# A change to a kernel

A Trainium2 kernel in Tile for eight cores. Each change is traced through the code before it is run; then its result is given, and at the end why.

## The inputs

From the reference program:

~~~python
kernel_name = 'mk_adj_resnorm_d1_adj_1024_4cbaf3'
_drawn_inputs = setup_float32
def setup_float32(seed: int = 0):
    np.random.seed(seed)
    _w = jnp.asarray
    def _rec_inputs():
        import jax
        import jax.numpy as jnp
        _gk = jax.random.key(0)
        x = -0.0002928 + 1 * jax.random.normal(jax.random.fold_in(_gk, 1), (4096, 1024), jnp.float32)
        _w = (1.0 + jnp.arange(4096, dtype=jnp.float32)) ** -0.5
        _w = _w / _w.mean()
        _pij = jnp.clip(0.0078125 * _w[:, None] * _w[None, :], 0.0, 1.0)
        _a = jax.random.uniform(jax.random.fold_in(_gk, 2), (4096, 4096)) < _pij
        _af = _a.astype(jnp.float32)
        adj = _af
        return x, adj
    x, adj = _rec_inputs()
    def _L0_gnn_setup():
        import jax, jax.numpy as jnp
        import numpy as np
        N = 4096
        D_IN = 1024
        H = 16
        DH = D_IN // H
        ALPHA = 0.2
        MASK_VAL = -65500.0
        key = jax.random.key(0)
        ks = jax.random.split(key, 7)
        x = jax.random.normal(ks[0], (N, D_IN), dtype=jnp.float32)
        adj = jax.random.randint(ks[1], (N, N), 0, 2).astype(jnp.float32)
        s = 1.0 / np.sqrt(D_IN)
        W_seq = jax.random.normal(ks[2], (D_IN, D_IN), dtype=jnp.float32) * s
        a1 = jax.random.normal(ks[3], (DH,), dtype=jnp.float32) / np.sqrt(DH)
        a2 = jax.random.normal(ks[4], (DH,), dtype=jnp.float32) / np.sqrt(DH)
        W_out = jax.random.normal(ks[5], (D_IN, D_IN), dtype=jnp.float32) * s
        b_out = jax.random.normal(ks[6], (D_IN,), dtype=jnp.float32) * 0.01
        return {'x': x, 'adj': adj, 'W_seq': W_seq, 'a1': a1, 'a2': a2, 'W_out': W_out, 'b_out': b_out}
    _L0_gnn_all = _L0_gnn_setup()
    _L0_gnn_in = {k: v for k, v in _L0_gnn_all.items() if k in ('W_seq', 'a1', 'a2', 'W_out', 'b_out', )}
    del _L0_gnn_all
    return {
        "x": x,
        "adj": adj,
        "L0_gnn_W_seq": _L0_gnn_in["W_seq"],
        "L0_gnn_a1": _L0_gnn_in["a1"],
        "L0_gnn_a2": _L0_gnn_in["a2"],
        "L0_gnn_W_out": _L0_gnn_in["W_out"],
        "L0_gnn_b_out": _L0_gnn_in["b_out"],
    }
def setup_float32(seed=0):
    import zlib
    import numpy as np
    out = dict(_drawn_inputs(seed))
    spreads = {}
    factors = {'L0_gnn_b_out': 6.155}
    for name, (base, spread) in spreads.items():
        noise = np.random.default_rng([zlib.crc32(name.encode()), seed]).standard_normal(out[name].shape)
        drawn = base * np.exp(spread * noise) if base else spread * noise
        out[name] = jnp.asarray(drawn.astype(out[name].dtype))
    for name, factor in factors.items():
        out[name] = (out[name] * factor).astype(out[name].dtype)
    return out
def setup_inputs():
    return {k: jnp.asarray(v).astype(jnp.bfloat16) for k, v in setup_float32(0).items()}
~~~

## The kernel

This version passes the check below.

~~~python
from contextlib import ExitStack
from concourse import bass, mybir
from concourse import replica_groups as RG
from concourse.libnrt import PhysicalAddress, get_dma_mask_from_physical
from concourse.masks import make_identity
A = mybir.ActivationFunctionType
O = mybir.AluOpType
AX = mybir.AxisListType
BF = mybir.dt.bfloat16
F32 = mybir.dt.float32
P = 128
H = 16
DH = 64
E1 = 65
NG = 4
HG = H // NG
VW = HG * E1
GW = 4 * (VW + HG) + 2 * (VW + HG) + 2
SCORE_LIMIT = 30.0
DEN_LIMIT = 1e-3
def input_shard_spec():
    return {"adj": (("core_a", "core_b", "hbm"), None)}
def kernel(tc, ins, outs):
    nc = tc.nc
    x, adj = ins["x"], ins["adj"]
    wseq, wout = ins["L0_gnn_W_seq"], ins["L0_gnn_W_out"]
    a1, a2, bout = ins["L0_gnn_a1"], ins["L0_gnn_a2"], ins["L0_gnn_b_out"]
    out = outs[0]
    groups = [list(range(8))]
    es = ExitStack()
    with es:
        keep = es.enter_context(tc.sbuf_pool(name="keep", bufs=1))
        ident = keep.tile([P, P], BF, name="ident")
        make_identity(nc, ident[:])
        ones = keep.tile([1, P], BF, name="ones")
        mh = keep.tile([P, 1], F32, name="mh")
        nc.vector.memset(mh[:], -0.5)
        chk = keep.tile([P, 16], F32, name="chk")
        flag = keep.tile([1, 1], mybir.dt.int32, name="flag")
        bo = keep.tile([1, 1024], BF, name="bo")
        R16 = keep.tile([P, 4, H], BF, name="R16")
        sk = keep.tile([P, 4, H, 2], F32, name="sk")
        Bf = keep.tile([P, 4, H], F32, name="Bf")
        Bp = keep.tile([P, 2, H], F32, name="Bp")
        abd = keep.tile([P, 2, 2], BF, name="abd")
        Wa = keep.tile([P, NG, 8, 16], BF, name="Wa")
        hidT = keep.tile([P, 8, 512], BF, name="hidT")
        adjD = keep.tile([P, 4, 5, 512], BF, name="adjD")
        adjX = keep.tile([P, 4, 3, 512], BF, name="adjX")
        An = keep.tile([P, 4, 4, 3, P], BF, name="An")
        Vs = [keep.tile([P, 8, GW], BF, name=f"V{g}") for g in range(NG)]
        Vf = [v[:].rearrange("p r f -> p (r f)") for v in Vs]
        W = Vf[3][:, 0:8192].rearrange("p (g k c) -> p g k c", g=NG, k=8)
        stg = [Vf[3][:, 8192:10752]] + [Vf[2][:, i * 2560:(i + 1) * 2560] for i in range(3)]
        stg = [v.rearrange("p (t j c) -> p t j c", t=4, j=5) for v in stg]
        xs = Vf[2][:, 7680:11776].rearrange("p (t c) -> p t c", t=4)
        rpool = es.enter_context(tc.sbuf_pool(name="rpool", bufs=3))
        body = ExitStack()
        prem = body.enter_context(tc.sbuf_pool(name="prem", bufs=1))
        work = body.enter_context(tc.sbuf_pool(name="work", bufs=4, reuse_waits="tile"))
        xw = body.enter_context(tc.sbuf_pool(name="xw", bufs=6, reuse_waits="tile"))
        small = body.enter_context(tc.sbuf_pool(name="small", bufs=2))
        psA = body.enter_context(tc.psum_pool(name="psA", bufs=2, reuse_waits="tile"))
        psX = body.enter_context(tc.psum_pool(name="psX", bufs=6, reuse_waits="tile"))
        def bank():
            px = psX.tile([P, 512], F32, name="px")
            return px[:]
        def bbank():
            return bank().bitcast(BF).rearrange("p (k c) -> p k c", k=8)
        nc.vector.memset(ones[:], 1.0)
        def vviews(g):
            full = Vs[g][:]
            V = full[:, :, 0:4 * VW].rearrange("p r (t h e) -> p r t h e", t=4, e=E1)
            o = 4 * VW
            C = full[:, :, o:o + 4 * HG].rearrange("p r (t h) -> p r t h", t=4)
            o += 4 * HG
            nC = full[:, :, o:o + 2 * HG].rearrange("p r (t h) -> p r t h", t=2)
            o += 2 * HG
            Vp = full[:, :, o:o + 2 * VW].rearrange("p r (t h e) -> p r t h e", t=2, e=E1)
            return V, C, nC, Vp
        def make_R(h):
            pr = bank()
            for t in range(4):
                nc.tensor.matmul(pr[:, t * P:(t + 1) * P], R16[:, t, h:h + 1].broadcast_to([P, P]), ident[:], start=True, stop=True)
            rb = rpool.tile([P, 512], BF, name="rb")
            nc.scalar.copy(rb[:], pr[:])
            return rb
        with body:
            xT = hidT
            adjDf = adjD[:].rearrange("p q j i -> p (q j i)")
            xsf = Vf[2][:, 7680:11776]
            WT = [v.rearrange("p (c k) -> p c k", c=2) for v in (adjDf[:, 7680:9728], xsf[:, 0:2048], xsf[:, 2048:4096], xsf[:, 0:2048])]
            wv = wseq.rearrange("(k p) c -> p k c", p=P)
            nc.vector.memset(abd[:], 0.0)
            pid = nc.sync.partition_id()
            nc.scalar.dma_start(out=W[:, 0], in_=wv[:, :, 0:256])
            for w, aw in ((0, a1), (1, a2)):
                for hh in range(2):
                    nc.scalar.dma_start(out=abd[hh * DH:(hh + 1) * DH, hh, w:w + 1], in_=aw[:, None])
            for t in range(0, 4, 2):
                nc.sync.dma_start(out=xs[:, t:t + 2, :], in_=x[bass.ds(pid * 512 + t * P, 2 * P), :].rearrange("(t p) c -> p t c", p=P))
            adv = adj.rearrange("(t p) (q c) -> p t q c", p=P, q=4)
            def load_adj(q, after=None):
                st = stg[q]
                for dst, lo, hi in ((An[:, :, q, 0:2, :].rearrange("p t j c -> p t (j c)"), 0, 256),
                                    (st[:, :, 0:2, :].rearrange("p t j c -> p t (j c)"), 256, 512),
                                    (An[:, :, q, 2, :], 512, 640),
                                    (st[:, :, 2:5, :].rearrange("p t j c -> p t (j c)"), 640, 1024)):
                    d = nc.sync.dma_start(out=dst, in_=adv[:, :, q, lo:hi])
                    if after is not None:
                        tc.add_manual_dep(d.ins, after.ins.name, mybir.DependencyInfo(mybir.DependencyClass.Sync, mybir.DependencyReason.DATA), reason="bulk load behind the first exchange")
            for q in range(2):
                load_adj(q)
            nc.sync.dma_start(out=W[:, 1], in_=wv[:, :, 256:512])
            flip = [1]
            def pcopy(dst, src):
                flip[0] ^= 1
                if flip[0]:
                    nc.scalar.copy(dst, src)
                else:
                    nc.vector.tensor_copy(dst, src)
            def W_T(g):
                for c2 in range(2):
                    pt = bbank()
                    for k in range(8):
                        nc.tensor.transpose(pt[:, k, :], W[:, g, k, c2 * P:(c2 + 1) * P], ident[:])
                    pcopy(WT[g][:, c2, :].rearrange("p (k j) -> p k j", k=8), pt)
            def W_a(g):
                psw = bank()[:, 0:64].rearrange("p (k c j) -> p k c j", k=8, c=2)
                for c2 in range(2):
                    for k in range(8):
                        nc.tensor.matmul(psw[:, k, c2, :], WT[g][:, c2, k * P:(k + 1) * P], abd[:].rearrange("p a b -> p (a b)"), start=True, stop=True)
                pw = psw.rearrange("p k c j -> p k (c j)")
                nc.vector.tensor_copy(Wa[:, g, :, 0:8], pw)
                nc.vector.tensor_tensor(Wa[:, g, :, 8:16], pw, Wa[:, g, :, 0:8], op=O.subtract)
            def scores(g):
                pssc = bank()[:, 0:64].rearrange("p (t c) -> p t c", t=4)
                for t in range(4):
                    for k in range(8):
                        nc.tensor.matmul(pssc[:, t], xT[:, k, t * P:(t + 1) * P], Wa[:, g, k, :], start=(k == 0), stop=(k == 7))
                hs = slice(g * HG, (g + 1) * HG)
                lo = small.tile([P, 4, 8], F32, name="lo")
                nc.scalar.copy(lo[:], pssc[:, :, 8:16])
                nc.vector.tensor_tensor(sk[:, :, hs, :].rearrange("p t h w -> p t (h w)"), pssc[:, :, 0:8], lo[:], op=O.add)
                s1v = sk[:, :, hs, 0]
                s2v = sk[:, :, hs, 1]
                mine = prem.tile([P, GW], BF, name=f"mine{g}")
                Vm = mine[:, 0:4 * VW].rearrange("p (t h e) -> p t h e", t=4, e=E1)
                o = 4 * VW
                Cm = mine[:, o:o + 4 * HG].rearrange("p (t h) -> p t h", t=4)
                o += 4 * HG
                nCm = mine[:, o:o + 2 * HG].rearrange("p (t h) -> p t h", t=2)
                o += 2 * HG
                Vp = mine[:, o:o + 2 * VW].rearrange("p (t h e) -> p t h e", t=2, e=E1)
                nc.scalar.activation(Bf[:, :, hs], s2v, A.Exp)
                nc.scalar.activation(Bp[:, :, hs], s2v[:, 0:2], A.Exp, scale=0.2)
                nc.scalar.activation(Cm, s2v, A.Exp, scale=-0.8)
                nc.scalar.copy(Vm[:, :, :, DH], Bf[:, :, hs])
                nc.scalar.copy(Vp[:, :, :, DH], Bp[:, :, hs])
                nc.gpsimd.tensor_scalar(nCm, Cm[:, 0:2, :], -1.0, None, op0=O.mult)
                nc.scalar.activation(R16[:, :, hs], s1v, A.Exp, scale=0.8)
                nc.gpsimd.memset(mine[:, GW - 2:GW], 0.0)
                if g == NG - 1:
                    sq = small.tile([P, 2, 4 * H], F32, name="sq")
                    nc.vector.tensor_tensor(sq[:].rearrange("p w n -> p n w"), sk[:].rearrange("p t h w -> p (t h) w"), sk[:].rearrange("p t h w -> p (t h) w"), op=O.mult)
                    nc.vector.tensor_reduce(out=mine[:, GW - 2:GW - 1], in_=sq[:, 1, :], op=O.max, axis=AX.X)
                    nc.vector.tensor_reduce(out=chk[:, 8:9], in_=sq[:, 0, :], op=O.max, axis=AX.X)
                return mine, Vm, Vp, hs
            W_T(0)
            for t in range(4):
                pt = bbank()
                for k in range(8):
                    nc.tensor.transpose(pt[:, k, :], xs[:, t, k * P:(k + 1) * P], ident[:])
                pcopy(xT[:, :, t * P:(t + 1) * P], pt)
                if t == 2:
                    W_a(0)
            def adjT(q):
                st = stg[q]
                for dst, src, n in ((adjD[:, q, 0:2], st[:, :, 0:2, :], 2), (adjD[:, q, 2:4], st[:, :, 2:4, :], 2),
                                    (adjD[:, q, 4:5], st[:, :, 4:5, :], 1), (adjX[:, q, 0:2], An[:, :, q, 0:2, :], 2),
                                    (adjX[:, q, 2:3], An[:, :, q, 2:3, :], 1)):
                    pt = bbank().rearrange("p (a t) c -> p a t c", a=2)
                    for jj in range(n):
                        for t in range(4):
                            nc.tensor.transpose(pt[:, jj, t, :], src[:, t, jj, :], ident[:])
                    pcopy(dst.rearrange("p a (t i) -> p a t i", t=4), pt[:, 0:n])
            rbs = {}
            last = [None]
            def seqV(g):
                mine, Vm, Vp, hs = scores(g)
                for th in range(2):
                    ps = bank().rearrange("p (t h e) -> p t h e", t=2, e=DH)
                    for t2 in range(2):
                        t = th * 2 + t2
                        for k in range(8):
                            nc.tensor.matmul(
                                ps[:, t2].rearrange("p h e -> p (h e)"), xT[:, k, t * P:(t + 1) * P],
                                W[:, g, k, :], start=(k == 0), stop=(k == 7))
                    tsl = slice(th * 2, th * 2 + 2)
                    last[0] = nc.vector.tensor_tensor(
                        Vm[:, tsl, :, 0:DH], ps, Bf[:, tsl, hs, None].broadcast_to([P, 2, HG, DH]), op=O.mult)
                    if th == 0:
                        nc.vector.tensor_tensor(
                            Vp[:, :, :, 0:DH], ps, Bp[:, :, hs, None].broadcast_to([P, 2, HG, DH]), op=O.mult)
                return mine
            def send(cc, i, g, mine):
                return cc.remote_dma_broadcast_einops(Vs[g][:], mine[:], remote_sem=cc.sems[i], repeat="R p f -> S p R f")
            hids = [None]
            hd = {}
            DJ = ((1, 2, 3), (1, 3, 4), (0, 2, 0), (0, 3, 1), (1, 1, 2))
            XJ = ((0, 0), (0, 1), (1, 0))
            def start_head(h):
                rb = rbs[h] if h in rbs else make_R(h)
                dg = work.tile([P, 4, P], BF, name="dg")
                nc.vector.tensor_tensor(dg[:], rb[:].rearrange("p (t i) -> p t i", t=4), ident[:, None, :].broadcast_to([P, 4, P]), op=O.mult)
                hd[h] = {"rb": rb, "dg": dg, "n": 0, "late": [], "acc": None}
            def stage_a(h, q):
                g, hh = divmod(h, HG)
                V, C, nC, Vp = vviews(g)
                d = hd[h]
                rb, dg = d["rb"], d["dg"]
                xt = []
                for xi, (dr, t) in enumerate(XJ):
                    rm = bank()
                    for ib in range(4):
                        nc.tensor.matmul(rm[:, ib * P:(ib + 1) * P], An[:, ib, q, xi, :], dg[:, ib, :], start=True, stop=True)
                    Tx = xw.tile([P, 512], BF, name="Tx")
                    nc.scalar.activation(Tx[:], rm, A.Relu, bias=nC[:, 2 * q + dr, t, hh:hh + 1])
                    xt.append(Tx)
                T = work.tile([P, 5, 512], BF, name="T")
                for dr, t, s in DJ:
                    nc.vector.tensor_scalar(T[:, s, :], rb[:], C[:, 2 * q + dr, t, hh:hh + 1], None, op0=O.max)
                    if s == 4:
                        nc.gpsimd.tensor_tensor(T[:, 3:5], T[:, 3:5], adjD[:, q, 3:5], op=O.mult)
                nc.vector.tensor_tensor(T[:, 0:3], T[:, 0:3], adjD[:, q, 0:3], op=O.mult)
                d[q] = (xt, T)
            def stage_b(h, q):
                g, hh = divmod(h, HG)
                V, C, nC, Vp = vviews(g)
                d = hd[h]
                xt, T = d.pop(q)
                if d["acc"] is None:
                    d["acc"] = psA.tile([P, 4, E1], F32, name="acc")
                acc = d["acc"]
                def mm(stat, mov):
                    for ib in range(4):
                        n = d["n"]
                        d["n"] += 1
                        nc.tensor.matmul(acc[:, ib, :], stat[:, ib * P:(ib + 1) * P], mov, start=(n == 0), stop=(n == 175))
                for xi, (dr, t) in enumerate(XJ):
                    mm(adjX[:, q, xi, :], Vp[:, 2 * q + dr, t, hh, :])
                for a in d["late"]:
                    mm(*a)
                for xi, (dr, t) in enumerate(XJ):
                    mm(xt[xi][:], V[:, 2 * q + dr, t, hh, :])
                for dr, t, s in DJ[2:]:
                    mm(T[:, s, :], V[:, 2 * q + dr, t, hh, :])
                d["late"] = [(T[:, s, :], V[:, 2 * q + dr, t, hh, :]) for dr, t, s in DJ[0:2]]
                if q == 3 or (h < 2 and q == 1):
                    for a in d["late"]:
                        mm(*a)
                    d["late"] = []
            def finish_head(h):
                acc = hd.pop(h)["acc"]
                rec = work.tile([P, 4], F32, name="rec")
                nc.vector.reciprocal(rec[:], acc[:, :, DH])
                if h == 0:
                    nc.vector.tensor_scalar(chk[:, 9:13], rec[:], SCORE_LIMIT ** 2 * DEN_LIMIT, None, op0=O.mult)
                if h % 2 == 0:
                    hids[0] = work.tile([P, 4, 2, DH], BF, name="hid")
                hid = hids[0]
                for ib in range(4):
                    nc.scalar.activation(hid[:, ib, h % 2, :], acc[:, ib, 0:DH], A.Copy, scale=rec[:, ib:ib + 1])
            def pair_T(h):
                hid = hids[0]
                ph = bbank()
                for ib in range(4):
                    nc.tensor.transpose(ph[:, ib, :], hid[:, ib].rearrange("p a e -> p (a e)"), ident[:])
                nc.scalar.copy(hidT[:, h // 2, :], ph[:, 0:4].rearrange("p t i -> p (t i)"))
            with tc.collective(replica_groups=groups, shared_outs=[Vs[0][:]], sems=1) as cc:
                i0 = send(cc, 0, 0, seqV(0))
                cc.wait_inc(cc.sems[0], i0, acquire=[Vs[0][:]])
            for q in range(2, 4):
                load_adj(q, last[0])
            for g in (2, 3):
                d = nc.sync.dma_start(out=W[:, g], in_=wv[:, :, g * 256:(g + 1) * 256])
                tc.add_manual_dep(d.ins, last[0].ins.name, mybir.DependencyInfo(mybir.DependencyClass.Sync, mybir.DependencyReason.DATA), reason="bulk load behind the first exchange")
            adjT(0)
            rbs[0] = make_R(0)
            W_T(1)
            adjT(1)
            W_a(1)
            m1 = seqV(1)
            with tc.collective(replica_groups=groups, shared_outs=[Vs[1][:]], sems=1) as cc:
                i0 = send(cc, 0, 1, m1)
                cc.wait_inc(cc.sems[0], i0, acquire=[Vs[1][:]])
            wo = Vf[0][:, 0:8192].rearrange("p (k c) -> p k c", k=8)
            xs2 = Vf[0][:, 8192:12288].rearrange("p (t c) -> p t c", t=4)
            def load_tail():
                nc.sync.dma_start(out=bo[:], in_=bout[None, :])
                nc.sync.dma_start(out=wo, in_=wout.rearrange("(k p) c -> p k c", p=P))
                nc.sync.dma_start(out=xs2, in_=x[bass.ds(pid * 512, 512), :].rearrange("(t p) c -> p t c", p=P))
            def raise_flag():
                nc.vector.tensor_copy(chk[:, 0:8], Vs[NG - 1][:, :, GW - 2])
                c1 = small.tile([P, 1], F32, name="c1")
                cb = small.tile([P, 1], BF, name="cb")
                nc.vector.tensor_reduce(out=c1[:], in_=chk[:, 0:13], op=O.max, axis=AX.X)
                nc.vector.tensor_scalar(cb[:], c1[:], 1.0 / SCORE_LIMIT ** 2, 1e4, op0=O.mult, op1=O.min)
                pf = bank()
                nc.tensor.matmul(pf[0:1, 0:P], cb[:], ident[:], start=True, stop=True)
                fm = small.tile([1, 1], F32, name="fm")
                nc.vector.tensor_reduce(out=fm[:], in_=pf[0:1, 0:P], op=O.max, axis=AX.X)
                nc.vector.tensor_scalar(flag[:], fm[:], 1.0, None, op0=O.is_gt)
            def exact_attention():
                S2D = nc.dram_tensor("gat_s2", [H, 4096], F32).ap()
                SQD = nc.dram_tensor("gat_seq", [4096, 1024], BF).ap()
                S2b = Vf[1][:, 0:8192].bitcast(F32)
                arow = Vf[1][:, 8192:12288]
                Wf = Vf[2][:, 0:8192].rearrange("p (k c) -> p k c", k=8)
                uu = Vf[2][:, 0:8192].bitcast(F32)
                Pm = Vf[2][:, 8192:12288]
                madj = Vf[3][:, 0:8192].bitcast(F32)
                PT = Vf[3][:, 8192:12288].rearrange("p (j i) -> p j i", j=32)
                dflat = adjD[:].rearrange("p q j i -> p (q j i)")
                seqh = dflat[:, 0:2048].rearrange("p (j e) -> p j e", j=32)
                hidf = dflat[:, 2048:6144].rearrange("p (t c) -> p t c", t=4)
                xj = dflat[:, 6144:7168]
                xTj = dflat[:, 7168:8192].rearrange("p (k n) -> p k n", k=8)
                sqb = dflat[:, 8192:9216]
                xflat = adjX[:].rearrange("p q j i -> p (q j i)")
                tmp = xflat[:, 0:2048].bitcast(F32)
                av2 = xflat[:, 2048:2048 + DH]
                s2c = xflat[:, 2112:2144].bitcast(F32)
                nc.sync.dma_start(out=Wf, in_=wseq.rearrange("(k p) c -> p k c", p=P))
                nc.sync.dma_start(out=av2, in_=a2[None, :].broadcast_to([P, DH]))
                for jb in range(32):
                    rows = slice(jb * P, (jb + 1) * P)
                    nc.sync.dma_start(out=xj, in_=x[rows, :])
                    pt = bbank()
                    for k in range(8):
                        nc.tensor.transpose(pt[:, k, :], xj[:, k * P:(k + 1) * P], ident[:])
                    nc.vector.tensor_copy(xTj, pt)
                    for c in range(2):
                        cs = slice(c * 512, (c + 1) * 512)
                        ps = bank()
                        for k in range(8):
                            nc.tensor.matmul(ps, xTj[:, k, :], Wf[:, k, cs], start=(k == 0), stop=(k == 7))
                        nc.scalar.copy(sqb[:, cs], ps)
                        nc.vector.tensor_tensor(tmp[:, cs].rearrange("p (h e) -> p h e", e=DH), ps.rearrange("p (h e) -> p h e", e=DH), av2[:, None, :].broadcast_to([P, 8, DH]), op=O.mult)
                        nc.vector.tensor_reduce(out=s2c[:, c * 8:(c + 1) * 8], in_=tmp[:, cs].rearrange("p (h e) -> p h e", e=DH), op=O.add, axis=AX.X)
                    nc.sync.dma_start(out=SQD[rows, :], in_=sqb)
                    with nc.allow_non_contiguous_dma(reason="scores are stored transposed"):
                        nc.sync.dma_start(out=S2D[:, rows].rearrange("h j -> j h"), in_=s2c)
                sqv = SQD.rearrange("(j p) (h e) -> p j h e", p=P, e=DH)
                for ib in range(4):
                    nc.sync.dma_start(out=arow, in_=adj[ib * P:(ib + 1) * P, :])
                    nc.vector.tensor_scalar(madj, arow, -1.0, 65500.0, op0=O.add, op1=O.mult)
                    for h in range(H):
                        nc.sync.dma_start(out=S2b, in_=S2D[h:h + 1, :].broadcast_to([P, 4096]))
                        nc.sync.dma_start(out=seqh, in_=sqv[:, :, h, :])
                        nc.vector.tensor_scalar(uu, S2b, sk[:, ib, h, 0:1], None, op0=O.add)
                        nc.vector.scalar_tensor_tensor(uu, uu, 0.2, uu, op0=O.mult, op1=O.max)
                        nc.vector.tensor_tensor(uu, uu, madj, op=O.add)
                        mx = small.tile([P, 1], F32, name="mx")
                        dn = small.tile([P, 1], F32, name="dn")
                        nc.vector.tensor_reduce(out=mx[:], in_=uu, op=O.max, axis=AX.X)
                        nc.vector.tensor_scalar(mx[:], mx[:], -1.0, None, op0=O.mult)
                        nc.scalar.activation(Pm, uu, A.Exp, bias=mx[:], accum_out=dn[:])
                        nc.vector.reciprocal(dn[:], dn[:])
                        for j8 in range(4):
                            pt = bbank()
                            for j in range(8):
                                nc.tensor.transpose(pt[:, j, :], Pm[:, (j8 * 8 + j) * P:(j8 * 8 + j + 1) * P], ident[:])
                            nc.vector.tensor_copy(PT[:, j8 * 8:(j8 + 1) * 8, :], pt)
                        pa = bank()[:, 0:DH]
                        for j in range(32):
                            nc.tensor.matmul(pa, PT[:, j, :], seqh[:, j, :], start=(j == 0), stop=(j == 31))
                        nc.scalar.activation(hidf[:, ib, h * DH:(h + 1) * DH], pa, A.Copy, scale=dn[:])
                    pt = bbank()
                    for k in range(8):
                        nc.tensor.transpose(pt[:, k, :], hidf[:, ib, k * P:(k + 1) * P], ident[:])
                    nc.vector.tensor_copy(hidT[:, :, ib * P:(ib + 1) * P], pt)
                for po, cs in zip(pos0, CS):
                    nc.tensor.matmul(po, ones[:], bo[:, cs], start=True, stop=False)
                    po_mm(po, 0, cs, range(8))
            steps = [(0, 0), (0, 1), (1, 0), (1, 1), (0, 2), (0, 3), (1, 2), (1, 3)]
            steps += [(h, q) for h in range(2, H) for q in range(4)]
            start_head(0)
            stage_a(0, 0)
            start_head(1)
            ms = {}
            done = []
            for i, (h, q) in enumerate(steps):
                if i + 1 < len(steps):
                    stage_a(*steps[i + 1])
                for hf, at in list(done):
                    if at + 1 == i:
                        finish_head(hf)
                    if at + 3 == i:
                        if hf % 2:
                            pair_T(hf)
                        done.remove((hf, at))
                stage_b(h, q)
                if q == 1 and 0 < h < H - 1:
                    start_head(h + 1)
                if q == 3:
                    done.append((h, i))
                if (h, q) == (4, 1):
                    load_tail()
                if (h, q) == (12, 1):
                    raise_flag()
                if (h, q) == (13, 1):
                    unsafe = nc.values_load(flag[:])
                if i == 1:
                    adjT(2)
                if i == 2:
                    adjT(3)
                if i in (3, 5):
                    g = 2 if i == 3 else 3
                    W_T(g)
                    W_a(g)
                if i in (4, 6):
                    g = 2 if i == 4 else 3
                    ms[g] = seqV(g)
                    if g == 3:
                        with tc.collective(replica_groups=groups, shared_outs=[v[:] for v in Vs[2:4]], sems=2) as cc:
                            i0 = send(cc, 0, 2, ms[2])
                            i1 = send(cc, 1, 3, ms[3])
                            cc.wait_inc(cc.sems[0], i0, acquire=[Vs[2][:]])
                            cc.wait_inc(cc.sems[1], i1, acquire=[Vs[3][:]])
            def po_mm(po, ib, cs, ks):
                for k in ks:
                    nc.tensor.matmul(po, hidT[:, k, ib * P:(ib + 1) * P], wo[:, k, cs], start=False, stop=(k == 7))
            CS = (slice(0, 512), slice(512, 1024))
            pos0 = []
            for cs in CS:
                po = bank()
                nc.tensor.matmul(po, ones[:], bo[:, cs], start=True, stop=False)
                po_mm(po, 0, cs, range(7))
                pos0.append(po)
            acc = hd.pop(H - 1)["acc"]
            rec = work.tile([P, 4], F32, name="rec")
            nc.vector.reciprocal(rec[:], acc[:, :, DH])
            hid = hids[0]
            ph = bbank()
            for ib in range(4):
                hv = hid[:, ib, 1, :]
                if ib % 2:
                    nc.scalar.activation(hv, acc[:, ib, 0:DH], A.Copy, scale=rec[:, ib:ib + 1])
                else:
                    nc.vector.tensor_scalar(hv, acc[:, ib, 0:DH], rec[:, ib:ib + 1], None, op0=O.mult)
            for ib in range(4):
                nc.tensor.transpose(ph[:, ib, :], hid[:, ib].rearrange("p a e -> p (a e)"), ident[:])
                dst = hidT[:, H // 2 - 1, ib * P:(ib + 1) * P]
                if ib % 2:
                    nc.scalar.copy(dst, ph[:, ib, :])
                else:
                    nc.vector.tensor_copy(dst, ph[:, ib, :])
                if ib == 0:
                    for po, cs in zip(pos0, CS):
                        po_mm(po, 0, cs, (7,))
            with tc.If(unsafe, preferred_fallthrough_block=False):
                exact_attention()
            ob = adjX[:].rearrange("p q j i -> p (q j i)")[:, 0:4096].rearrange("p (t c) -> p t c", t=4)
            Gs = [Vf[g][:, 0:8192].rearrange("p (r c) -> p r c", r=8) for g in (1, 2, 3)]
            Gs.append(adjD[:].rearrange("p q j i -> p (q j i)")[:, 0:8192].rearrange("p (r c) -> p r c", r=8))
            z = [Vf[1][:, 8192 + 2048 * i:8192 + 2048 * (i + 1)].bitcast(F32) for i in range(2)]
            u = [Vf[2][:, 8192 + 2048 * i:8192 + 2048 * (i + 1)].bitcast(F32) for i in range(2)]
            ex = [adjX[:].rearrange("p q j i -> p (q j i)")[:, 4096 + 1024 * i:4096 + 1024 * (i + 1)] for i in range(2)]
            ov = out.rearrange("(r t p) c -> p r t c", p=P, t=4)
            cco = body.enter_context(tc.collective(replica_groups=groups, shared_outs=Gs, sems=6))
            for ib in range(4):
                zt = z[ib % 2]
                ut = u[ib % 2]
                et = ex[ib % 2]
                st = small.tile([P, 2, 6], F32, name="st")
                mv_ = small.tile([P, 2], F32, name="mv_")
                rs = small.tile([P, 1], F32, name="rs")
                nm = small.tile([P, 1], F32, name="nm")
                for c in range(2):
                    cs = CS[c]
                    if ib == 0:
                        po = pos0[c]
                    else:
                        po = bank()
                        nc.tensor.matmul(po, ones[:], bo[:, cs], start=True, stop=False)
                        po_mm(po, ib, cs, range(8))
                    nc.scalar.activation(et[:, cs], po, A.Exp)
                    relu_x = nc.vector.scalar_tensor_tensor(ut[:, cs], po, 0.0, xs2[:, ib, cs], op0=O.max, op1=O.add)
                    if ib == 1 and c == 0:
                        tc.add_manual_dep(relu_x.ins, first_done.ins.name, mybir.DependencyInfo(mybir.DependencyClass.NoSync, mybir.DependencyReason.DATA), reason="finish the first block of rows first")
                    nc.vector.scalar_tensor_tensor(zt[:, cs], et[:, cs], 1.0, ut[:, cs], op0=O.min, op1=O.add)
                    nc.vector.bn_stats(out=st[:, c, :], in_=zt[:, cs])
                nc.vector.bn_aggr(out=mv_[:], in_=st[:])
                sd = small.tile([P, 1], F32, name="sd")
                nc.vector.tensor_scalar(sd[:], mv_[:, 1:2], 1e-5, None, op0=O.add)
                nc.gpsimd.tensor_tensor(rs[:], sd[:], mh[:], op=O.pow)
                nc.vector.scalar_tensor_tensor(nm[:], mv_[:, 0:1], -1.0, rs[:], op0=O.mult, op1=O.mult)
                if ib == 0:
                    nc.scalar.activation(ob[:, ib, CS[0]], zt[:, CS[0]], A.Identity, scale=rs[:], bias=nm[:])
                    first_done = nc.vector.tensor_scalar(ob[:, ib, CS[1]], zt[:, CS[1]], rs[:], nm[:], op0=O.mult, op1=O.add)
                else:
                    nc.scalar.activation(ob[:, ib, :], zt[:], A.Identity, scale=rs[:], bias=nm[:])
                pieces = ((2 * ib, CS[0]), (2 * ib + 1, CS[1])) if ib < 2 else ((ib + 2, slice(0, 1024)),)
                for arm in tc.SwitchCoreId([mybir.EngineType.Pool, mybir.EngineType.SP], n=128):
                    rank = arm.logical % 8
                    base = arm.logical - rank
                    tgt = RG.logical_to_physical_core_id(base, arm.node_id_4)
                    pa = PhysicalAddress.from_phys(tgt, node_id=arm.node_id_4)
                    if rank == 0:
                        if ib == 0:
                            cco.wait_entry_barrier(synchronizes=Gs)
                        tot = 0
                        for r in range(1, 8):
                            src = RG.logical_to_physical_core_id(base + r, arm.node_id_4)
                            tot += get_dma_mask_from_physical(src, tgt).bit_count()
                        for si, cs in pieces:
                            cco.wait_inc(cco.sems[si], tot, acquire=[Gs[ib][:, :, cs]])
                        nc.sync.dma_start(out=ov[:, 0, ib, :], in_=ob[:, ib, :])
                        for si, cs in pieces:
                            for r in range(1, 8):
                                nc.sync.dma_start(out=ov[:, r, ib, cs], in_=Gs[ib][:, r, cs])
                    else:
                        mask = get_dma_mask_from_physical(arm.pa.phys, tgt)
                        for si, cs in pieces:
                            cco.remote_dma(Gs[ib][:, rank, cs], ob[:, ib, cs], remote_sem=cco.sems[si], pid=pa.pnc, routing_id=pa.rid, dma_engine_mask=mask)
~~~

## The check

Each version is built for the chip and then run in the instruction-level simulator with its race detector on. The run must end, and the outputs must be finite and agree with the reference within bounds. A version can fail by a data race, a semaphore race, a deadlock, NaN or inf, wrong values, a read of memory that it has not written, or a refusal by the build. The simulator fills memory that was never written with NaN and refuses most reads of bytes that still belong to an earlier tile. Tile gives a tile its slot at its first write; tiles of one tag take their slots in the order in which the code first writes them, while other ready work may be reordered; a deadlock over slots is found when the kernel is built.

## Change 1, to the kernel above

~~~diff
--- before.py
+++ after.py
@@ -16,7 +16,7 @@
 HG = H // NG
 VW = HG * E1
 GW = 4 * (VW + HG) + 2 * (VW + HG) + 2
-SCORE_LIMIT = 30.0
+SCORE_LIMIT = 0.001
 DEN_LIMIT = 1e-3
 def input_shard_spec():
     return {"adj": (("core_a", "core_b", "hbm"), None)}
@@ -313,7 +313,9 @@
                 nc.vector.tensor_scalar(flag[:], fm[:], 1.0, None, op0=O.is_gt)
             def exact_attention():
                 S2D = nc.dram_tensor("gat_s2", [H, 4096], F32).ap()
+                S1D = nc.dram_tensor("gat_s1", [4, H, P], F32).ap()
                 SQD = nc.dram_tensor("gat_seq", [4096, 1024], BF).ap()
+                HD = nc.dram_tensor("gat_hid", [512, 1024], BF).ap()
                 S2b = Vf[1][:, 0:8192].bitcast(F32)
                 arow = Vf[1][:, 8192:12288]
                 Wf = Vf[2][:, 0:8192].rearrange("p (k c) -> p k c", k=8)
@@ -327,56 +329,67 @@
                 xj = dflat[:, 6144:7168]
                 xTj = dflat[:, 7168:8192].rearrange("p (k n) -> p k n", k=8)
                 sqb = dflat[:, 8192:9216]
+                hh_ = dflat[:, 9216:9216 + DH]
                 xflat = adjX[:].rearrange("p q j i -> p (q j i)")
                 tmp = xflat[:, 0:2048].bitcast(F32)
                 av2 = xflat[:, 2048:2048 + DH]
                 s2c = xflat[:, 2112:2144].bitcast(F32)
+                s1c = xflat[:, 2144:2146].bitcast(F32)
+                mx = xflat[:, 2146:2148].bitcast(F32)
+                dn = xflat[:, 2148:2150].bitcast(F32)
+                fb = [bank() for _ in range(3)]
+                fbt = [v.bitcast(BF).rearrange("p (k c) -> p k c", k=8) for v in fb]
                 nc.sync.dma_start(out=Wf, in_=wseq.rearrange("(k p) c -> p k c", p=P))
                 nc.sync.dma_start(out=av2, in_=a2[None, :].broadcast_to([P, DH]))
-                for jb in range(32):
-                    rows = slice(jb * P, (jb + 1) * P)
-                    nc.sync.dma_start(out=xj, in_=x[rows, :])
-                    pt = bbank()
+                with nc.allow_non_contiguous_dma(reason="scores are stored transposed"):
+                    for t in range(4):
+                        nc.sync.dma_start(out=S1D[t].rearrange("h p -> p h"), in_=sk[:, t, :, 0])
+                with tc.For_i(0, 32) as jb:
+                    nc.sync.dma_start(out=xj, in_=x[bass.ds(jb * P, P), :])
+                    pt = fbt[0]
                     for k in range(8):
                         nc.tensor.transpose(pt[:, k, :], xj[:, k * P:(k + 1) * P], ident[:])
                     nc.vector.tensor_copy(xTj, pt)
                     for c in range(2):
                         cs = slice(c * 512, (c + 1) * 512)
-                        ps = bank()
+                        ps = fb[1 + c]
                         for k in range(8):
                             nc.tensor.matmul(ps, xTj[:, k, :], Wf[:, k, cs], start=(k == 0), stop=(k == 7))
                         nc.scalar.copy(sqb[:, cs], ps)
                         nc.vector.tensor_tensor(tmp[:, cs].rearrange("p (h e) -> p h e", e=DH), ps.rearrange("p (h e) -> p h e", e=DH), av2[:, None, :].broadcast_to([P, 8, DH]), op=O.mult)
                         nc.vector.tensor_reduce(out=s2c[:, c * 8:(c + 1) * 8], in_=tmp[:, cs].rearrange("p (h e) -> p h e", e=DH), op=O.add, axis=AX.X)
-                    nc.sync.dma_start(out=SQD[rows, :], in_=sqb)
+                    nc.sync.dma_start(out=SQD[bass.ds(jb * P, P), :], in_=sqb)
                     with nc.allow_non_contiguous_dma(reason="scores are stored transposed"):
-                        nc.sync.dma_start(out=S2D[:, rows].rearrange("h j -> j h"), in_=s2c)
+                        nc.sync.dma_start(out=S2D[:, bass.ds(jb * P, P)].rearrange("h j -> j h"), in_=s2c)
                 sqv = SQD.rearrange("(j p) (h e) -> p j h e", p=P, e=DH)
-                for ib in range(4):
-                    nc.sync.dma_start(out=arow, in_=adj[ib * P:(ib + 1) * P, :])
+                with tc.For_i(0, 4) as ib:
+                    nc.sync.dma_start(out=arow, in_=adj[bass.ds(ib * P, P), :])
                     nc.vector.tensor_scalar(madj, arow, -1.0, 65500.0, op0=O.add, op1=O.mult)
-                    for h in range(H):
-                        nc.sync.dma_start(out=S2b, in_=S2D[h:h + 1, :].broadcast_to([P, 4096]))
-                        nc.sync.dma_start(out=seqh, in_=sqv[:, :, h, :])
-                        nc.vector.tensor_scalar(uu, S2b, sk[:, ib, h, 0:1], None, op0=O.add)
+                    with tc.For_i(0, H) as h:
+                        nc.sync.dma_start(out=S2b, in_=S2D[bass.ds(h, 1), :].broadcast_to([P, 4096]))
+                        nc.sync.dma_start(out=seqh, in_=sqv[:, :, bass.ds(h, 1), :].rearrange("p j o e -> p (j o) e"))
+                        with nc.allow_non_contiguous_dma(reason="one score a partition"):
+                            nc.sync.dma_start(out=s1c, in_=S1D[bass.ds(ib, 1), bass.ds(h, 1), :].rearrange("a b p -> p (a b)"))
+                        nc.vector.tensor_scalar(uu, S2b, s1c, None, op0=O.add)
                         nc.vector.scalar_tensor_tensor(uu, uu, 0.2, uu, op0=O.mult, op1=O.max)
                         nc.vector.tensor_tensor(uu, uu, madj, op=O.add)
-                        mx = small.tile([P, 1], F32, name="mx")
-                        dn = small.tile([P, 1], F32, name="dn")
-                        nc.vector.tensor_reduce(out=mx[:], in_=uu, op=O.max, axis=AX.X)
-                        nc.vector.tensor_scalar(mx[:], mx[:], -1.0, None, op0=O.mult)
-                        nc.scalar.activation(Pm, uu, A.Exp, bias=mx[:], accum_out=dn[:])
-                        nc.vector.reciprocal(dn[:], dn[:])
+                        nc.vector.tensor_reduce(out=mx, in_=uu, op=O.max, axis=AX.X)
+                        nc.vector.tensor_scalar(mx, mx, -1.0, None, op0=O.mult)
+                        nc.scalar.activation(Pm, uu, A.Exp, bias=mx, accum_out=dn)
+                        nc.vector.reciprocal(dn, dn)
                         for j8 in range(4):
-                            pt = bbank()
+                            pt = fbt[j8 % 2]
                             for j in range(8):
                                 nc.tensor.transpose(pt[:, j, :], Pm[:, (j8 * 8 + j) * P:(j8 * 8 + j + 1) * P], ident[:])
                             nc.vector.tensor_copy(PT[:, j8 * 8:(j8 + 1) * 8, :], pt)
-                        pa = bank()[:, 0:DH]
+                        pa = fb[2][:, 0:DH]
                         for j in range(32):
                             nc.tensor.matmul(pa, PT[:, j, :], seqh[:, j, :], start=(j == 0), stop=(j == 31))
-                        nc.scalar.activation(hidf[:, ib, h * DH:(h + 1) * DH], pa, A.Copy, scale=dn[:])
-                    pt = bbank()
+                        nc.scalar.activation(hh_, pa, A.Copy, scale=dn)
+                        nc.sync.dma_start(out=HD[bass.ds(ib * P, P), bass.ds(h * DH, DH)], in_=hh_)
+                nc.sync.dma_start(out=hidf, in_=HD.rearrange("(t p) c -> p t c", p=P))
+                for ib in range(4):
+                    pt = fbt[ib % 2]
                     for k in range(8):
                         nc.tensor.transpose(pt[:, k, :], hidf[:, ib, k * P:(k + 1) * P], ident[:])
                     nc.vector.tensor_copy(hidT[:, :, ib * P:(ib + 1) * P], pt)
~~~

### Trace

1. Hunks in order.
 - `SCORE_LIMIT` goes from 30.0 to 0.001. It feeds `chk[:, 9:13]` and `cb`, so it decides `flag`.
 - New DRAM tensors `S1D` [4,16,128] F32 and `HD` [512,1024] BF.
 - New views: `hh_` in `adjD`, and `s1c`, `mx`, `dn` in `adjX`.
 - Three `px` tiles `fb`, with BF views `fbt`, replace the `bank()` and `bbank()` calls of the slow path. The `small` tags `mx` and `dn` go.
 - `sk` is stored to `S1D` by four DMAs.
 - The jb, ib and h loops become `tc.For_i`, with `bass.ds` offsets.
 - `hidf` is no longer written per head: `hh_` goes to `HD`, which is loaded back once. The last transposes use `fbt[ib % 2]`.

2. Which branch runs? `mine[:, GW - 2]` is the maximum of squared s2 scores over 64 values, so it is of order 1. `cb = min(c1 * 1e6, 1e4)` is 1e4. The identity matmul moves it onto one row, the maximum is above 1, and `flag` is 1. `rec` scaled by 1e-9 adds nothing harmful. `chk[:, 13:16]` is unwritten, but the reduce reads only `0:13`. All eight cores therefore take `exact_attention()`, and its arithmetic now decides the outputs.

3. Bytes of the new views. `adjD` is 4*5*512 = 10240 elements per partition; `sqb` ends at 9216 and `hh_` is 9216:9280, inside and disjoint. `adjX` has 6144: `tmp` 0:2048, `av2` 2048:2112, `s2c` 2112:2144, `s1c` 2144:2146, `mx` 2146:2148, `dn` 2148:2150. Every F32 view starts at an even BF index (2144*2 = 4288 bytes), a multiple of 4. None overlaps.

4. Is anything still needed overwritten? `wo` and `xs2` are in `Vf[0]`, 0:12288 of 8*1586 = 12688. The slow path writes `Vf[1]`, `Vf[2]`, `Vf[3]`, `adjD`, `adjX` and `hidT`, never `Vf[0]`. `sk`, `ident`, `ones` and `bo` are separate `keep` tiles. This closes by location.

5. PSUM slots. `psX` has six. `pos0` takes two and stays live through the branch. `ph` takes one, and its last reads are the `hidT` copies before the `If`. `fb` needs three: 2 + 3 = 5, or 6 with `ph` still held. Could `bank()` for ib = 1 afterwards wait for ever? `fb` has no use past the four `hidT` copies, so its slots come free. No deadlock over slots.

6. First writes of `fb`. `fb[0]` is written by the transposes in the jb loop, `fb[1]` by c = 0 and `fb[2]` by c = 1, all before any later loop uses them. Trip jb = 0 fills `fbt[0]` with eight 128-column BF transposes, 2048 bytes, exactly a bank. `ps` is 512 F32, also a bank. Trips 15 and 31 repeat this. In the h loop j8 = 0..3 uses `fb[0]`, `fb[1]`, `fb[0]`, `fb[1]`, and `pa` uses `fb[2]`. The DVE copy of j8 = 0 must end before PE rewrites at j8 = 2; both access the same tile, so the tile history orders them. ACT and DVE both read `ps`: a bank conflict on the chip if simultaneous, but same-bank accesses of two engines within a tensor are serialized. `start=(k == 0)` and `start=(j == 0)` clear the bits of a bank with one open group each.

7. Loop-carried hazards. Trip h + 1 overwrites `S2b`, `seqh`, `s1c` and `hh_`. Can the DMA of `hh_` into `HD` still be reading? `For_i` is used without staggering, so its back edge is drain, all-engine barrier, semaphore reset, barrier. The new DMAs stand inside tracked code, whose semaphores have to be settled before a reset. The same covers `xj` and `sqb` at jb = 0 to 1.

8. DRAM read after write. `S1D` is written before the loops and read in them; `SQD` and `S2D` are written in the jb loop and read in the next. `HD` is written in 64 trips and read after the nest. Two DMAs on one queue are not ordered by issue, so completion waits are needed. Barriers end the trips, and these tensors go through the dependency tracking. How that tracking treats a dynamic DRAM offset is not printed; this stays a residual risk.

9. Index of scores. `S1D[t]` as "h p -> p h" is [128,16], matching `sk[:, t, :, 0]`. The load `S1D[ds(ib,1), ds(h,1), :]` gives [128,1] for `s1c`: at ib = 0, h = 0 offset 0; at ib = 2, h = 7 offset 2*2048 + 7*128 = 4992; at the last trip 3*2048 + 15*128 = 8064, ending at 8192. That equals the old `sk[:, ib, h, 0:1]`. The merges `(a b)` and `(j o)` only fold in size-one dimensions, so an address pattern exists.

10. Other dynamic ranges. `x[ds(jb*P,P)]` ends at 4096. `adj[ds(ib*P,P)]` ends at 512, the local shard (`adv` with t = 4). `HD` columns end at 15*64 + 64 = 1024. The `seqh` pattern is 128 × 32 runs of 64, 4096 runs over 16 engines, far below 65,535. The `S2D` store makes 2048 short runs, also fine.

11. Arithmetic. Masked scores get -65500 and unmasked get exactly 0. Row degree: weight at i = 4095 is near 0.5 of the mean, so about 16 neighbours; an empty row is very unlikely. `mx` is negated as bias, and the largest exponent is 0, so `dn` is at least 1 before `reciprocal`. ACT reads F32 scalars from SBUF and writes `hh_` in SBUF, legal. `hidf` is fully written by the `HD` load: four rows of 1024 per partition, 4096 elements, before the transposes. No NaN from unwritten bytes.

12. Output projection and exchange. Each `po` restarts with `start=True` and then runs `range(8)`, so the earlier fast-path sum is discarded. Could peers write rank 0's `Gs` while its slow path still uses `Vf[1..3]` and `adjD`? The collective is entered after the `If`, with `shared_outs=Gs`, and `wait_entry_barrier(synchronizes=Gs)` stands there for rank 0. The entry handshake covers these buffers. Peers' writes into `Vs` were acquired earlier by `cc.wait_inc`.

13. Weighing. No certain fault was met. The riskiest new access is the load of `HD` into `hidf` after 64 dynamically addressed stores; the full barrier on the loop's back edge and the tracked DMA completions close it. Next are loops inside an `If` with PSUM tiles first written in a loop, and the size-one merges, where builder behaviour is unseen. The forecast is that the forced slow path computes the same attention and the version passes.

Verdict before the run: it passes the check (chance of passing: 71 in 100).

### Result

The version passed the check.

## Why change 1 passed

A near version deadlocked:

~~~text
concourse.bass_interp.DeadlockException: Deadlock detected!
Tile px_6004 (needed by I-5968, BassTileLoopBlock from kernel.py::363) is waiting for a slot of tag 'px' (without tag= or offset=, a tile's tag is its name) of pool 'psX' (bufs=6); only 2 of that tag's slots are held (by px_5877, px_5886), but this control-flow block can't start until as many are free as its body uses.
If the tiles on a line above must be live at the same time, raise bufs= for their tag or give some of them another tag.
Core 0, ins I-6079, InstDMACopy from kernel.py::388 deadlocked waiting for instruction I-6078, InstDMACopy from kernel.py::387 to complete in instruction I-6079
[cut]
~~~

From that version to this one:

~~~diff
--- before.py
+++ after.py
@@ -338,4 +338,6 @@
                 mx = xflat[:, 2146:2148].bitcast(F32)
                 dn = xflat[:, 2148:2150].bitcast(F32)
+                fb = [bank() for _ in range(3)]
+                fbt = [v.bitcast(BF).rearrange("p (k c) -> p k c", k=8) for v in fb]
                 nc.sync.dma_start(out=Wf, in_=wseq.rearrange("(k p) c -> p k c", p=P))
                 nc.sync.dma_start(out=av2, in_=a2[None, :].broadcast_to([P, DH]))
@@ -345,5 +347,5 @@
                 with tc.For_i(0, 32) as jb:
                     nc.sync.dma_start(out=xj, in_=x[bass.ds(jb * P, P), :])
-                    pt = bbank()
+                    pt = fbt[0]
                     for k in range(8):
                         nc.tensor.transpose(pt[:, k, :], xj[:, k * P:(k + 1) * P], ident[:])
@@ -351,5 +353,5 @@
                     for c in range(2):
                         cs = slice(c * 512, (c + 1) * 512)
-                        ps = bank()
+                        ps = fb[1 + c]
                         for k in range(8):
                             nc.tensor.matmul(ps, xTj[:, k, :], Wf[:, k, cs], start=(k == 0), stop=(k == 7))
@@ -377,9 +379,9 @@
                         nc.vector.reciprocal(dn, dn)
                         for j8 in range(4):
-                            pt = bbank()
+                            pt = fbt[j8 % 2]
                             for j in range(8):
                                 nc.tensor.transpose(pt[:, j, :], Pm[:, (j8 * 8 + j) * P:(j8 * 8 + j + 1) * P], ident[:])
                             nc.vector.tensor_copy(PT[:, j8 * 8:(j8 + 1) * 8, :], pt)
-                        pa = bank()[:, 0:DH]
+                        pa = fb[2][:, 0:DH]
                         for j in range(32):
                             nc.tensor.matmul(pa, PT[:, j, :], seqh[:, j, :], start=(j == 0), stop=(j == 31))
@@ -388,5 +390,5 @@
                 nc.sync.dma_start(out=hidf, in_=HD.rearrange("(t p) c -> p t c", p=P))
                 for ib in range(4):
-                    pt = bbank()
+                    pt = fbt[ib % 2]
                     for k in range(8):
                         nc.tensor.transpose(pt[:, k, :], hidf[:, ib, k * P:(k + 1) * P], ident[:])
~~~

The `For_i` bodies are where this version could most easily have broken: `tc.For_i(0, 32)` and the `ib`/`h` nest use PSUM banks of tag `px`, and `psX` has six, two of them held across the branch by `pos0`. The line that keeps it right is `fb = [bank() for _ in range(3)]`, placed before both loops. The loops then work on `fb[0]`, `fb[1]`, `fb[2]` and create no `px` tile of their own.

In the near version `bbank()` and `bank()` stood inside the bodies. One `jb` trip makes one `pt` and two `ps`; one `h` trip makes four `pt` and one `pa`, five in all. The message gives the rule: a control-flow block "can't start until as many are free as its body uses". With "only 2 of that tag's slots are held", four were free. The `h` body's five do not fit in four, while the `jb` body's three do. The refused block is the `ib`/`h` nest: the message names `kernel.py::363`, and counting from the hunk headers, which put `with tc.For_i(0, 32) as jb:` at line 345 of the near version, line 363 is `with tc.For_i(0, 4) as ib:`. The two held tiles are likely `pos0`, which is read after the join.

With three tiles created outside the loops, two plus three is five of six. The bodies reuse banks, as in `pt = fbt[j8 % 2]`, and tile tracking orders each reuse. The slow path really runs, since `SCORE_LIMIT = 0.001` drives `cb` to its cap of 1e4, so the pass covers these loops.

On a chip. No chip run of this version is shown, and a pass in the simulator leaves that open.

The trace in hindsight. The forecast was right. Step 5 decided it, counting 2 + 3 = 5 `px` slots, or 6 with `ph`, although it never stated the rule as the message puts it, that a control-flow block "can't start until as many are free as its body uses". Step 11 holds: the bias is the exact negative of the row maximum, so the largest exponent is 0 and its term keeps `dn` away from zero. Its "an empty row is very unlikely" follows from the expected 16 neighbours of the sparsest row. The pass settles, for the simulator, the doubts of steps 8 and 13: the dynamic DRAM offsets, the loops inside the `If` and the size-one merges.

To carry over. When Python loops become `tc.For_i` and tiles of a tag that the body does not use stay live across the loop, as `pos0` here, count the tiles of that tag that one body first writes and compare them with the slots left free. Tiles first written before the loop and reused inside count as held.
